# A change to a kernel

A Trainium2 kernel in raw Bass. Each change is traced through the code before it is run; then its result is given, and at the end why.

## The inputs

From the reference program:

~~~python
kernel_name = 'mk_gnn_preln_d2_gnn_r32_72d554'
~~~

The reference program's inputs, by name, type and shape:

~~~text
x: float32 [3125, 256]
src: int32 [53125]
dst: int32 [53125]
edge_attr_64: float32 [53125, 64]
L0_gnn_W1: float32 [64, 256]
L0_gnn_b1: float32 [256]
L0_gnn_W2: float32 [256, 256]
L0_gnn_b2: float32 [256]
L0_gnn_U1: float32 [512, 256]
L0_gnn_c1: float32 [256]
L0_gnn_U2: float32 [256, 256]
L0_gnn_c2: float32 [256]
L1_gnn_W_in: float32 [256, 256]
L1_gnn_b_in: float32 [256]
L1_gnn_W_out: float32 [256, 256]
L1_gnn_b_out: float32 [256]
~~~

## The kernel

This version passes the check below. Parts that the changes do not touch are left out, as marked.

~~~python
import concourse.bass as bass
from concourse import mybir
from contextlib import ExitStack
FP32 = mybir.dt.float32
FP16 = mybir.dt.float16
BF16 = mybir.dt.bfloat16
I32 = mybir.dt.int32
U32 = mybir.dt.uint32
ALU = mybir.AluOpType
ACT = mybir.ActivationFunctionType
AX = mybir.AxisListType
N_NODES = 3125
N_EDGES = 53125
# ... lines 14 to 16 left out
NT = N_NODES // P
EC = N_EDGES // P
NSTEPS = 6
EPS = 1e-5
WIN = 128
GW = 1
GRP = WIN * GW
NW = 4
TURNS = ((N_EDGES + NT * (GRP - 1)) // GRP + NW - 1) // NW
# ... lines 26 to 31 stand in the diff
Q = 25
NPATCH = N_NODES // Q
PPB = P // Q
PW = 4
KEYS = NT * Q
# ... lines 37 to 40 left out
CH = 5
# ... lines 42 to 51 left out
        self.eng, self.sem, self.n = eng, sem, 0
# ... lines 53 to 56 left out
def prepare(nc, t, x, src, dst, h_dram, ids_dram):
    with ExitStack() as ctx:
        sb = lambda n, s, d: ctx.enter_context(nc.sbuf_tensor(n, s, d))
        sem = lambda n: ctx.enter_context(nc.semaphore(n))
# ... lines 61 to 66 left out
        here = sb("here", [CHK, (N_EDGES - 1) // CHK], I32)
        after = sb("after", [CHK, (N_EDGES - 1) // CHK], I32)
        falls = sb("falls", [CHK, 1], FP32)
        fell = sb("fell", [CHK, (N_EDGES - 1) // CHK], FP32)
        bucket = sb("bucket", [P, EC], FP32)
        bucket_h = sb("bucket_h", [P, EC], FP16)
        hot = sb("hot", [P, NT, EC], FP16)
        pick = sb("pick", [P, 2 * NT - 1], FP16)
        tab = sb("tab", [NT, 4], FP32)
# ... lines 76 to 81 stand in the diff
            sem(n) for n in ("made", "prep_chain", "var_ready", "std_ready", "norm_ready", "h_ready", "h_out"))
        ids_copied = sem("ids_copied")
        ids_in, next_in, hot_made, histogram, falls_ready, groups_ready, ends_set, passed_ready, rows_set = (
            sem(n) for n in ("ids_in", "next_in", "hot_made", "histogram", "falls_ready", "groups_ready", "ends_set",
                             "passed_ready", "rows_set"))
# ... lines 87 to 90 left out
        def _(sp):
            sp.dma_start(t.dst_i[:, :], dst.rearrange("(p c) -> p c", p=P)).then_inc(ids_in, 16)
            sp.dma_start(here[:, :], dst[0:N_EDGES - 1].rearrange("(p c) -> p c", p=CHK)).then_inc(next_in, 16)
            sp.dma_start(after[:, :], dst[1:N_EDGES].rearrange("(p c) -> p c", p=CHK)).then_inc(next_in, 16)
            for k, a in enumerate((src, dst)):
                sp.dma_start(ids_dram[k:k + 1, :], a.rearrange("(o n) -> o n", o=1)).then_inc(ids_copied, 16)
# ... lines 97 to 106 left out
        def _(pool):
            pool.iota(t.cols_i[:, :], pattern=[[1, COLS]], base=0, channel_multiplier=0).then_inc(made, 1)
            pool.wait_ge(made, 1)
            pool.tensor_copy(t.cols_all[:, :], t.cols_i[:, :]).then_inc(made, 1)
            pool.tensor_copy(t.cols[:, :], t.cols_i[:, 0:128]).then_inc(made, 1)
            pool.memset(t.ident[:, :], 0.0).then_inc(made, 1)
            pool.memset(t.before[:, :], 1.0).then_inc(made, 1)
            pool.memset(t.ones[:, :], 1.0).then_inc(made, 1)
            pool.memset(t.ones_h[:, :], 1.0).then_inc(made, 1)
            pool.wait_ge(made, 7)
            pool.affine_select(out=t.ident[:, :], in_=t.ident[:, :], compare_op=ALU.not_equal, fill=1.0,
                               base=0, pattern=[[-1, 128]], channel_multiplier=1).then_inc(made, 1)
# ... lines 119 to 130 stand in the diff
                                        start=(b == 0), stop=(b == NT - 1))
            last.then_inc(histogram, 1)
            pe.wait_ge(falls_ready, 1)
            nc.tensor.matmul(ps[:, 8:9], t.ones[0:CHK, :], falls[:, :], start=True, stop=True)
# ... lines 135 to 140 stand in the diff
        @block.scalar
        def _(act):
            act.wait_ge(var_ready, 1)
            nc.scalar.activation(rstd[:, :], nmr[:, :], ACT.Sqrt).then_inc(std_ready, 1)
# ... lines 145 to 151 left out
        def _(dve):
            link = Link(dve, chain)
            v = nc.vector
            v.memset(pick[:, :], 0.0).then_inc(hot_made, 1)
# ... lines 156 to 162 stand in the diff
            link(v.tensor_scalar(bucket_h[:, :], bucket[:, :], MAGIC, None, ALU.subtract))
            for b in range(NT):
                v.tensor_scalar(hot[:, b, :], bucket_h[:, :], float(b), None, ALU.is_equal).then_inc(hot_made, 1)
            dve.wait_ge(next_in, 32)
# ... lines 167 to 183 left out
            link(v.tensor_scalar(groups, tot, GRP / 2 - 0.5, 1.0 / GRP, ALU.add, ALU.mult))
            link(v.tensor_scalar(groups, groups, MAGIC, None, ALU.add))
            v.tensor_scalar(groups, groups, MAGIC, None, ALU.subtract).then_inc(groups_ready, 1)
            dve.wait_ge(ends_set, 1)
            link(v.tensor_tensor(end, ps[0:NT, 0:1], groups, ALU.add))
            link(v.scalar_tensor_tensor(out=room, in0=groups, scalar=-float(GRP), in1=tot, op0=ALU.mult, op1=ALU.add))
            link(v.tensor_scalar(passed[:, 0, :], t.cols_all[0:NT, 0:NG], end, None, ALU.is_ge))
# ... lines 191 to 196 stand in the diff
            link(v.tensor_scalar(row_f[:, 1, :], row_f[:, 0, :], float(N_EDGES - GRP), None, ALU.min))
            link(v.tensor_tensor(t.group_first[:, :], row_f[:, 0, :], row_f[:, 1, :], ALU.subtract))
            link(v.tensor_copy(t.group_row[:, :], row_f[:, 1, :]))
            link(v.tensor_copy(t.group_bucket_i[:, :], t.group_bucket[:, :]))
            link(v.tensor_scalar(t.group_first[:, :], t.group_first[:, :], t.place[:, 0:1], FAR, ALU.is_gt, ALU.mult))
            link(v.scalar_tensor_tensor(out=t.group_first[:, :], in0=t.group_bucket[:, :], scalar=float(P),
                                        in1=t.group_first[:, :], op0=ALU.mult, op1=ALU.add))
def edge_sort(nc, t, src, attr, in_order, ids_dram):
    with ExitStack() as ctx:
        sb = lambda n, s, d: ctx.enter_context(nc.sbuf_tensor(n, s, d))
        sem = lambda n: ctx.enter_context(nc.semaphore(n))
        src_i = sb("src_i", [P, EC], I32)
        patch = sb("patch", [P, EC], FP32)
        cnt = sb("patch_cnt", [P, NPATCH], FP32)
        base = sb("base", [P, NPATCH], FP32)
        first = sb("first", [128, 2, NPATCH], FP32)
        ps = ctx.enter_context(nc.psum_tensor("ps_rank", [128, 512], FP32))
# ... lines 214 to 216 left out
        pos_i = sb("pos_i", [P, EC], I32)
        zeros = sb("zeros", [P, EC], FP32)
        attrs = sb("attrs", [P, 2, SLOT, R], FP32)
        slot_src = sb("slot_src", [P, 2, SLOT], I32)
        slot_dst = sb("slot_dst", [P, 2, SLOT], I32)
        slot_pos = sb("slot_pos", [P, 2, SLOT], I32)
        ids_in, chain, filled, passed, counted, totals, all_scattered, ids_copied = (
            sem("s_" + n) for n in ("ids_in", "chain", "filled", "passed", "counted", "totals", "all_scattered", "ids_copied"))
        attr_in = [sem("attr_in0"), sem("attr_in1")]
        scattered = [sem("scattered0"), sem("scattered1")]
        attr_v = attr.rearrange("(p c s) r -> p c s r", p=P, s=SLOT)
# ... lines 228 to 231 left out
        def _(sp):
# ... lines 233 to 236 left out
            with sp.If(sp.value_load(t.unsorted[0:1, 0:1], min_val=0, max_val=N_EDGES) > 0):
                sp.dma_start(src_i[:, :], src.rearrange("(p c) -> p c", p=P)).then_inc(ids_in, 16)
# ... lines 239 to 245 left out
                for k in range(2):
                    sp.dma_start(ids_dram[k:k + 1, :], in_order[k].rearrange("(o n) -> o n", o=1)).then_inc(ids_copied, 16)
                sp.wait_ge(ids_copied, 32)
        @block.gpsimd
        def _(pool):
            pool.memset(t.gate_cell[:, :], 0.0).then_inc(passed, 1)
            def scatter(q, turn):
                pool.wait_ge(filled, 2 * turn + q + 1)
                pool.wait_ge(passed, 2 * turn + q + 1)
                pool.tensor_tensor(t.gate_cell[:, 1:2], t.gate_cell[:, 0:1], t.gate_cell[:, 0:1], ALU.add).then_inc(passed, 1)
                for s in range(SLOT):
                    at = slot_pos[:, q, s:s + 1].bitcast(U32)
                    for to, what in zip(in_order, (slot_src[:, q, s:s + 1], slot_dst[:, q, s:s + 1], attrs[:, q, s, :])):
                        to = to if len(to.shape) == 2 else to.rearrange("(n o) -> n o", o=1)
                        pool.indirect_dma_start(out=to, out_offset=bass.IndirectOffsetOnAxis(ap=at, axis=0),
                                                in_=what, in_offset=None).then_inc(scattered[q], 16)
            with pool.If(pool.value_load(t.unsorted[0:1, 0:1], min_val=0, max_val=N_EDGES) > 0):
# ... lines 263 to 270 left out
        def _(pe):
            with pe.If(pe.value_load(t.unsorted[0:1, 0:1], min_val=0, max_val=N_EDGES) > 0):
                pe.wait_ge(counted, 1)
                nc.tensor.matmul(ps[:, 0:NPATCH], t.before[0:P, :], cnt[:, :], start=True, stop=True)
                nc.tensor.matmul(ps[:, 128:128 + NPATCH], t.ones[0:P, :], cnt[:, :], start=True, stop=True).then_inc(totals, 1)
        @block.vector
        def _(dve):
            v = nc.vector
            def fill(c, q, turn, landed):
# ... lines 280 to 282 left out
                v.tensor_copy(slot_src[:, q, :], src_i[:, bass.ds(c * SLOT, SLOT)]).then_inc(chain, 1)
                v.tensor_copy(slot_dst[:, q, :], t.dst_i[:, bass.ds(c * SLOT, SLOT)]).then_inc(chain, 1)
                v.tensor_copy(slot_pos[:, q, :], pos_i[:, bass.ds(c * SLOT, SLOT)]).then_inc(filled, 1)
            with dve.If(dve.value_load(t.unsorted[0:1, 0:1], min_val=0, max_val=N_EDGES) > 0):
# ... lines 287 to 291 left out
                link(v.tensor_scalar(patch[:, :], patch[:, :], MAGIC, None, ALU.subtract))
                n1 = link.n
                with dve.Fori(0, NPATCH) as b:
                    v.tensor_scalar(hot[:, :], patch[:, :], t.cols[0:P, bass.ds(b, 1)], None, ALU.is_equal).then_inc(chain, 1)
                    dve.wait_ge(chain, b * 2 + (n1 + 1))
                    v.tensor_reduce(cnt[:, bass.ds(b, 1)], hot[:, :], AX.X, ALU.add).then_inc(chain, 1)
# ... lines 298 to 301 left out
                link(v.tensor_copy(first[:, 1, :], ps[:, 128:128 + NPATCH]))
                link(v.tensor_tensor_scan(first[:, 0, :], t.ones[:, 0:NPATCH], first[:, 1, :], 0.0, ALU.mult, ALU.add))
                link(v.tensor_tensor(first[:, 0, :], first[:, 0, :], first[:, 1, :], ALU.subtract))
                link(v.tensor_tensor(base[:, :], ps[0:P, 0:NPATCH], first[0:P, 0, :], ALU.add))
                n2 = link.n
                with dve.Fori(0, NPATCH) as b:
                    v.tensor_scalar(hot[:, :], patch[:, :], t.cols[0:P, bass.ds(b, 1)], None, ALU.is_equal).then_inc(chain, 1)
                    dve.wait_ge(chain, b * 4 + (n2 + 1))
                    v.tensor_tensor_scan(rank[:, :], hot[:, :], zeros[:, :], base[:, bass.ds(b, 1)], ALU.add, ALU.add).then_inc(chain, 1)
# ... lines 311 to 325 left out
class Turn:
    def __init__(self, k, c, slots=2):
        self.n, self.half, self.slot = slots * k + c, k + c // slots, c % slots
def need(eng, sem, value):
    if not isinstance(value, int) or value > 0:
        eng.wait_ge(sem, value)
# ... lines 332 to 344 left out
def split_row(nc, link, t, parts, row, work):
# ... lines 346 to 348 left out
    link(v.tensor_copy(parts[:, :], row[:, :]))
    link(v.tensor_copy(hi, parts[:, :]))
    link(v.tensor_scalar(acc, hi, t.ident[0:3, 0:1], None, ALU.mult))
    link(v.tensor_tensor(rest, row[:, :], hi, ALU.subtract))
    link(v.tensor_copy(parts[:, :], rest))
    link(v.tensor_copy(hi, parts[:, :]))
    link(v.scalar_tensor_tensor(out=acc, in0=hi, scalar=t.ident[0:3, 1:2], in1=acc, op0=ALU.mult, op1=ALU.add))
    link(v.tensor_tensor(rest, rest, hi, ALU.subtract))
    link(v.scalar_tensor_tensor(out=acc, in0=rest, scalar=t.ident[0:3, 2:3], in1=acc, op0=ALU.mult, op1=ALU.add))
    link(v.tensor_copy(parts[:, :], acc))
def edge_messages(nc, t, x, h_dram, ids_dram, attr, attr_in_order, W1, b1, W2, b2):
    with ExitStack() as ctx:
        sb = lambda n, s, d: ctx.enter_context(nc.sbuf_tensor(n, s, d))
        pb = lambda n, s: ctx.enter_context(nc.psum_tensor(n, s, FP32))
        sem = lambda n: ctx.enter_context(nc.semaphore(n))
        w1 = sb("w1", [2 * R, D], FP32)
        w2 = sb("w2", [128, 2, D], FP32)
        b1c = sb("b1c", [128, 2], FP32)
        b2r = sb("b2r", [3, D], FP32)
        b2w = sb("b2w", [3, 3, D], FP32)
# ... lines 369 to 375 stand in the diff
        hid = sb("hid", [128, 2, 2, 2, 2 * WIN], FP32)
        gate = sb("gate", [128, NW, D], FP32)
        msg = sb("msg", [128, NW, D], FP32)
        msg_hi = sb("msg_hi", [128, 2, NW, D + 1], FP16)
        msg_lo = sb("msg_lo", [128, 2, NW, D], FP16)
        hot = sb("hot_dst", [128, 2, NW, 128], FP16)
        psT = pb("psT", [128, 512])
        psH = pb("psH", [128, 2, 2, 2 * WIN])
        psG = pb("psG", [128, NW, D])
        psA = pb("psA", [128, BANKS, 512])
        names = ["w_in", "b_split", "chain", "turned", "copied", "up_done", "hid_ready", "gate_done", "gate_ready",
                 "msg_ready", "high_ready", "low_ready", "ids_ready", "hot_ready", "sum_done", "sum_added", "passed"]
# ... lines 388 to 397 stand in the diff
            for odd in range(2):
                sp.dma_start(w1[odd * R:(odd + 1) * R, :], W1).then_inc(w_in, 16)
            sp.dma_start(w2[:, :, :], W2.rearrange("(m p) n -> p m n", p=128)).then_inc(w_in, 16)
            sp.dma_start(b1c[:, :], b1.rearrange("(m p) -> p m", p=128), allow_slow_non_contiguous=True).then_inc(w_in, 16)
            for r in range(3):
                sp.dma_start(b2r[r:r + 1, :], b2.rearrange("(o n) -> o n", o=1)).then_inc(w_in, 16)
            def loads(attr):
                def step(back):
                    g = back(0)
# ... lines 407 to 419 stand in the diff
            with sp.Else():
# ... lines 421 to 426 stand in the diff
                if g is None:
                    return
                need(pool, msg_ready, g.n - 1)
                pool.wait_ge(ids_ready, g.n + 1)
                pool.wait_ge(passed, g.n + 1)
                pool.tensor_tensor(t.gate_cell[:, 1:2], t.gate_cell[:, 0:1], t.gate_cell[:, 0:1], ALU.add).then_inc(passed, 1)
                for j in range(NW):
                    pool.indirect_dma_start(
                        out=hg[:, g.slot, j, :], out_offset=None, in_=h_dram[:, :],
                        in_offset=bass.IndirectOffsetOnAxis(ap=src_i[:, g.slot, j:j + 1].bitcast(U32), axis=0)
                    ).then_inc(hg_in[g.slot], 16)
# ... lines 438 to 445 stand in the diff
                    bank = j % BANKS
                    need(pe, sum_added, g.n * NW + bank_free[j])
                    nc.tensor.matmul(psA[:, bank, 0:D + 1], hot[:, g.slot, j, :], msg_hi[:, g.slot, j, :],
                                     start=True, stop=False)
                    nc.tensor.matmul(psA[:, bank, 0:D], hot[:, g.slot, j, :], msg_lo[:, g.slot, j, :],
                                     start=False, stop=True).then_inc(sum_done, 1)
            def down(g, windows):
                for j in windows:
                    for m in range(2):
                        last = nc.tensor.matmul(psG[:, j, :], hid[:, g.slot, j % 2, m, j // 2 * WIN:(j // 2 + 1) * WIN], w2[:, m, :],
                                                start=False, stop=(j % 2 == 1 and m == 1))
                return last
            def step(back):
                g = back(0)
                if g is not None:
                    pe.wait_ge(rec_in[g.slot], g.half * LOADS + LOADS)
                    need(pe, copied, g.n)
                    for pair in range(2):
                        last = nc.tensor.transpose(psT[:, pair * WIN:(pair + 1) * WIN],
                                                   at[:, g.slot, 2 * pair:2 * pair + 2, :].rearrange("p j r -> p (j r)"), t.ident[:, :])
# ... lines 466 to 472 left out
                if g is not None:
                    pe.wait_ge(copied, g.n + 1)
                    need(pe, hid_ready, g.n)
# ... lines 476 to 481 left out
                if g is not None:
                    pe.wait_ge(hid_ready, g.n + 1)
                    need(pe, gate_ready, g.n)
                    for half in range(2):
                        nc.tensor.matmul(psG[:, 2 * half:2 * half + 2, :].rearrange("p j d -> p (j d)"), t.ones_h[:, :],
# ... lines 487 to 494 left out
        def _(act):
            act.preload_act_table(ACT.Silu)
            act.wait_ge(w_in, 7 * 16)
            def step(back):
                g = back(0)
                if g is not None:
                    act.wait_ge(turned, g.n + 1)
                    need(act, up_done, g.n - 1)
                    nc.scalar.copy(rT[:, g.slot, :], psT[:, 0:2 * WIN]).then_inc(copied, 1)
                g = back(3)
                if g is not None:
                    act.wait_ge(msg_ready, g.n + 1)
                    need(act, sum_done, (g.n - 1) * NW)
                    nc.scalar.mul(msg_hi[:, g.slot, :, 0:D], msg[:, :, :], MSG_SCALE / 2).then_inc(high_ready, 1)
                g = back(1)
                if g is not None:
                    act.wait_ge(up_done, g.n + 1)
                    need(act, gate_done, g.n - 1)
# ... lines 513 to 516 left out
                if g is not None:
                    act.wait_ge(gate_done, g.n + 1)
                    need(act, msg_ready, g.n)
                    nc.scalar.activation(gate[:, :, :], psG[:, :, :], ACT.Tanh, scale=0.5).then_inc(gate_ready, 1)
# ... lines 521 to 526 left out
        def _(dve):
            link = Link(dve, chain)
            v = nc.vector
            link(v.memset(b2p[:, :, :], 0.0))
            link(v.memset(t.sums[:, :, :], 0.0))
            link(v.memset(msg_hi[:, :, :, D:D + 1], MSG_SCALE))
            dve.wait_ge(w_in, 7 * 16)
            split_row(nc, link, t, b2s, b2r, b2w)
# ... lines 535 to 540 stand in the diff
                    dve.wait_ge(sum_done, n + 1)
                    need(dve, sum_added, n)
                    at_b = t.sums[:, bass.ds(buckets[j], 1), :]
                    v.tensor_tensor(at_b, at_b, psA[0:P, j % BANKS:j % BANKS + 1, 0:D + 1], ALU.add).then_inc(sum_added, 1)
            def step(back):
                g4 = back(4)
                if g4 is not None:
                    buckets = [dve.value_load(t.group_bucket_i[0:1, bass.ds(g4.n * NW + j, 1)], min_val=0, max_val=NT - 1)
# ... lines 549 to 559 stand in the diff
                if g is not None:
                    dve.wait_ge(high_ready, g.n + 1)
                    v.scalar_tensor_tensor(out=msg_lo[:, g.slot, :, :], in0=msg[:, :, :], scalar=MSG_SCALE / 2,
                                           in1=msg_hi[:, g.slot, :, 0:D], op0=ALU.mult, op1=ALU.subtract).then_inc(low_ready, 1)
                if g4 is not None:
# ... lines 565 to 571 stand in the diff
                                    ALU.is_equal).then_inc(hot_ready, 1)
                    dve.wait_ge(gate_ready, g.n + 1)
                    dve.wait_ge(hg_in[g.slot], (g.half + 1) * (16 * NW))
                    need(dve, high_ready, g.n)
                    need(dve, low_ready, g.n)
# ... lines 577 to 579 left out
            dve.wait_ge(sum_added, NG)
def node_update(nc, t, ids_dram, U1, c1, U2, c2):
    with ExitStack() as ctx:
        sb = lambda n, s, d: ctx.enter_context(nc.sbuf_tensor(n, s, d))
        pb = lambda n, s: ctx.enter_context(nc.psum_tensor(n, s, FP32))
        sem = lambda n: ctx.enter_context(nc.semaphore(n))
# ... lines 586 to 605 left out
        def _(sp):
            sp.dma_start(u1[:, :, :], U1.rearrange("(m p) n -> p m n", p=128)).then_inc(w_in, 16)
            sp.dma_start(u2[:, :, :], U2.rearrange("(m p) n -> p m n", p=128)).then_inc(w_in, 16)
            sp.dma_start(c1c[:, :], c1.rearrange("(m p) -> p m", p=128), allow_slow_non_contiguous=True).then_inc(w_in, 16)
            for r in range(3):
                sp.dma_start(c2r[r:r + 1, :], c2.rearrange("(o n) -> o n", o=1)).then_inc(w_in, 16)
            load_patches(sp, t, (0, SHARE[0]), ids_dram, t.patches_in)
        @block.gpsimd
        def _(pool):
            def step(back):
                g = back(0)
                if g is not None:
                    need(pool, turned, g.n - 1)
                    pool.tensor_copy(cat[:, g.slot, 0, :], t.h[:, bass.ds(g.n, 1), :].rearrange("p o d -> p (o d)")).then_inc(sums_set, 1)
                    pool.tensor_copy(cat[:, g.slot, 1, :], t.sums[:, bass.ds(g.n, 1), 0:D].rearrange("p o d -> p (o d)")).then_inc(sums_set, 1)
            pipeline(pool, NT, DEPTH, step)
        @block.tensor
        def _(pe):
            pe.wait_ge(w_in, 6 * 16)
            pe.wait_ge(b_split, 1)
            def step(back):
                g = back(0)
                if g is not None:
                    pe.wait_ge(sums_set, g.n * 2 + 2)
                    need(pe, copied, g.n)
                    for m in range(4):
                        last = nc.tensor.transpose(psT[:, m, :], cat[:, g.slot, m // 2, (m % 2) * 128:(m % 2 + 1) * 128],
                                                   t.ident[0:P, 0:P])
                    last.then_inc(turned, 1)
                g = back(1)
                if g is not None:
                    pe.wait_ge(copied, g.n + 1)
                    need(pe, hid_ready, g.n)
# ... lines 639 to 644 left out
                if g is not None:
                    pe.wait_ge(hid_ready, g.n + 1)
                    need(pe, x1_ready, g.n)
# ... lines 648 to 670 left out
        def _(dve):
# ... lines 672 to 678 left out
            def step(back):
# ... lines 680 to 695 left out
                if g is not None:
                    if isinstance(g.n, int) and g.n == NT - 1:
                        dve.wait_ge(x1_ready, NT)
                    v.bn_stats(t.moments[:, bass.ds(g.n, 1), :].rearrange("p o d -> p (o d)"),
                               t.x1[:, bass.ds(g.n, 1), :].rearrange("p o d -> p (o d)")).then_inc(stats_ready, 1)
            pipeline(dve, NT, DEPTH + 1, step)
            dve.wait_ge(stats_ready, NT)
def node_input(nc, t, x1_dram, y_dram, ids_dram, Win, bin_):
    with ExitStack() as ctx:
        sb = lambda n, s, d: ctx.enter_context(nc.sbuf_tensor(n, s, d))
        pb = lambda n, s: ctx.enter_context(nc.psum_tensor(n, s, FP32))
        sem = lambda n: ctx.enter_context(nc.semaphore(n))
# ... lines 708 to 740 left out
        def _(pe):
            def step(back):
                g = back(0)
                if g is not None:
                    pe.wait_ge(h_ready, g.n + 1)
                    need(pe, copied, g.n)
                    turn_chunk(nc, psT, h2[:, g.slot, :, :], t.ident).then_inc(turned_, 1)
# ... lines 748 to 757 left out
        def _(act):
# ... lines 759 to 761 left out
            def step(back):
                g = back(0)
                if g is not None:
                    need(act, turned_, g.n - 1)
                    for n in range(CH):
                        at = bass.ds(g.n * CH + n, 1)
# ... lines 768 to 778 left out
                if g is not None:
                    act.wait_ge(y_ready, g.n + 1)
                    at = bass.ds(g.n * CH, CH)
                    for p0, p1 in PARTS:
                        act.dma_start(y_v[p0:p1, at, :], y[p0:p1, at, :]).then_inc(stored, 16)
# ... lines 784 to 787 left out
        def _(dve):
# ... lines 789 to 801 left out
            def step(back):
# ... lines 803 to 810 left out
                if g is not None:
# ... lines 812 to 817 left out
                    v.tensor_reduce(chunk_max[:, bass.ds(g.n, 1)], of_chunk, AX.XY, ALU.max, apply_absolute_value=True).then_inc(chunk_done, 1)
# ... lines 819 to 824 left out
def load_patches(eng, t, patches, ids_dram, loaded):
    with eng.Fori(*patches) as n:
        row = eng.value_load(t.patch_row[0:1, bass.ds(n, 1)], min_val=0, max_val=N_EDGES - PW * WIN)
        for k in range(2):
            eng.dma_start(t.patch_ids[:, k, bass.ds(n * PW, PW)],
                          ids_dram[k, bass.ds(row, PW * WIN)].rearrange("(p j) -> p j", j=PW)).then_inc(loaded, 16)
SHARE = (52, 87, NPATCH)
def count_edges(nc, t, y_dram, scaled_dram, pair_dram):
    with ExitStack() as ctx:
        sb = lambda n, s, d: ctx.enter_context(nc.sbuf_tensor(n, s, d))
        sem = lambda n: ctx.enter_context(nc.semaphore(n))
# ... lines 836 to 849 left out
        ps = [ctx.enter_context(nc.psum_tensor(f"ps_count{i}", [128, 2, 512], FP32)) for i in range(2)]
        chain, made, part_ready, key_ready, window_done, taken = (
            sem("c_" + n) for n in ("chain", "made", "part_ready", "key_ready", "window_done", "taken"))
# ... lines 853 to 874 left out
        def _(pool):
            pool.iota(first_i[:, :, :], pattern=[[Q, NPATCH], [0, PW]], base=0, channel_multiplier=0).then_inc(made, 1)
            pool.iota(cols_h[:, :], pattern=[[1, KEYS]], base=0, channel_multiplier=0,
                      allow_small_or_imprecise_dtypes=True).then_inc(made, 1)
            pool.memset(t.counts[:, NT * N_NODES:NT * N_NODES + 8], 0.0).then_inc(made, 1)
            pool.partition_all_reduce(t.big[:, 1:2], t.big[:, 0:1], 128, bass.bass_isa.ReduceOp.max).then_inc(max_all, 1)
            pool.wait_ge(scale_set, 1)
            for i, (c, n) in enumerate(parts):
# ... lines 883 to 892 left out
                pool.tensor_tensor(ys_rest[:, :, :], ys[:, :, :], pair[:, :, 0:HALF], ALU.subtract).then_inc(ys_left, 1)
# ... lines 894 to 927 left out
        def _(dve):
# ... lines 929 to 939 left out
            dve.wait_ge(made, 3)
# ... lines 941 to 952 left out
            v.tensor_scalar(t.scale[:, 1:2].bitcast(I32), bits(2), float(13 << 23), None, ALU.subtract).then_inc(scale_set, 1)
# ... lines 954 to 966 left out
def degrees(nc, t):
    with ExitStack() as ctx:
        sb = lambda n, s, d: ctx.enter_context(nc.sbuf_tensor(n, s, d))
        sem = lambda n: ctx.enter_context(nc.semaphore(n))
# ... lines 971 to 979 left out
        ps = ctx.enter_context(nc.psum_tensor("ps_patch", [128, 512], FP32))
# ... lines 981 to 983 left out
        def _(pool):
            pool.iota(place_i[:, :], pattern=[[-Q, PPB]], base=0, channel_multiplier=1).then_inc(place_made, 1)
# ... lines 986 to 1014 left out
def diffusion(nc, t, scaled_dram, pair_dram, d_dram):
    with ExitStack() as ctx:
        sb = lambda n, s, d: ctx.enter_context(nc.sbuf_tensor(n, s, d))
        sem = lambda n: ctx.enter_context(nc.semaphore(n))
        term = t.term
        acc = sb("acc", [P, NT, HALF], FP32)
        SL = 5
# ... lines 1022 to 1024 left out
        ps = [ctx.enter_context(nc.psum_tensor(f"ps_term{i}", [128, 512], FP32)) for i in range(SL)]
# ... lines 1026 to 1034 left out
        def steps(eng, do):
            for c in range(2):
                for i in range(NSTEPS):
                    at = (c * NSTEPS + i) * NT
# ... lines 1039 to 1074 left out
        def _(act):
            def do(c, i, g, at):
# ... lines 1077 to 1080 left out
                nc.scalar.activation(low[:, q, :], ps[q][0:P, HALF:2 * HALF], ACT.Copy,
                                     scale=t.inv_deg[:, 1, i, bass.ds(g.n, 1)]).then_inc(low_ready, 1)
                if i < NSTEPS - 1:
                    made = term[(i + 1) % 2]
                    act.wait_ge(val_ready, n + 1)
                    nc.scalar.copy(made[:, bass.ds(g.n, 1), 0:HALF], one(val[:, q, :])).then_inc(high_ready, 1)
                    act.wait_ge(rest_ready, n - c * NT + 1)
                    nc.scalar.mul(made[:, bass.ds(g.n, 1), HALF:2 * HALF], one(rest[:, q, :]), LOW).then_inc(term_ready, 1)
            steps(act, do)
        @block.vector
        def _(dve):
            v = nc.vector
            dve.sem_inc(term_ready, NT)
            def do(c, i, g, at):
                if i % 2 == 0 and isinstance(g.n, int) and g.n == 0:
                    if at > 0:
                        dve.wait_ge(val_ready, at)
# ... lines 1098 to 1107 left out
                if i < NSTEPS - 1:
                    dve.wait_ge(high_ready, n - c * NT + 1)
                    v.tensor_tensor(rest[:, q, :], val[:, q, :], term[(i + 1) % 2][:, bass.ds(g.n, 1), 0:HALF].rearrange("p o d -> p (o d)"),
                                    ALU.subtract).then_inc(rest_ready, 1)
# ... lines 1112 to 1121 left out
def gathered_diffusion(nc, t, y_dram, term_dram, d_dram, ids_dram):
    with ExitStack() as ctx:
        sb = lambda n, s, d: ctx.enter_context(nc.sbuf_tensor(n, s, d))
        sem = lambda n: ctx.enter_context(nc.semaphore(n))
        acc = sb("acc_all", [P, NT, D], FP32)
        total = sb("total", [P, NT, D], FP32)
        rows = sb("rows", [128, 2, GW, D], FP32)
# ... lines 1129 to 1131 left out
        ps = [ctx.enter_context(nc.psum_tensor(f"ps_gather{i}", [128, 512], FP32)) for i in range(2)]
        names = ["chain", "acc_in", "ids_ready", "hot_ready", "product", "added", "term_ready", "stored", "passed", "scaled", "out_done"]
        chain, acc_in, ids_ready, hot_ready, product, added, term_ready, stored, passed, scaled, out_done = (sem("e_" + n) for n in names)
# ... lines 1135 to 1140 left out
        def _(sp):
            with crowded(sp):
                sp.dma_start(acc[:, :, :], tiled(y_dram)).then_inc(acc_in, 16)
                for i in range(NSTEPS):
                    def step(back):
# ... lines 1146 to 1150 left out
                        row = sp.value_load(t.group_row[0:1, bass.ds(g.n, 1)], min_val=0, max_val=N_EDGES - GRP)
# ... lines 1152 to 1161 left out
        def _(pool):
            with crowded(pool):
                pool.memset(t.gate_cell[:, :], 0.0).then_inc(passed, 1)
                for i in range(NSTEPS):
                    def step(back):
# ... lines 1167 to 1171 left out
                        pool.wait_ge(ids_ready, n + 1)
                        if i > 0 and isinstance(g.n, int):
                            pool.wait_ge(stored, 16 * i)
                        pool.wait_ge(passed, n + 1)
                        pool.tensor_tensor(t.gate_cell[:, 1:2], t.gate_cell[:, 0:1], t.gate_cell[:, 0:1], ALU.add).then_inc(passed, 1)
                        for j in range(GW):
                            pool.indirect_dma_start(
                                out=rows[:, g.slot, j, :], out_offset=None, in_=(term_dram if i else y_dram)[:, :],
                                in_offset=bass.IndirectOffsetOnAxis(ap=idx[:, g.slot, j:j + 1].bitcast(U32), axis=0)
# ... lines 1181 to 1201 left out
        def _(dve):
            v = nc.vector
            with crowded(dve):
                for i in range(NSTEPS):
# ... lines 1206 to 1208 left out
                    def step(back):
                        g = back(0)
                        if g is not None:
                            n = g.n + i * NG
                            need(dve, rows_in[g.slot], landed(i, g))
                            dve.wait_ge(next_in[g.slot], (g.half + i * (NG // 2)) * 16 + 16)
                            v.tensor_copy(idx[:, g.slot, :], idx_next[:, g.slot, :]).then_inc(ids_ready, 1)
# ... lines 1216 to 1220 left out
                        if g is not None:
# ... lines 1222 to 1226 left out
                            v.tensor_tensor(at_b, at_b, ps[g.slot][0:P, 0:D].rearrange("p (o d) -> p o d", o=1), ALU.add).then_inc(added, 1)
                    pipeline(dve, NG, 1, step)
                    dve.wait_ge(added, (i + 1) * (NG + 1))
# ... lines 1230 to 1242 left out
        last = nc.tensor.transpose(psT[:, u // 4, (u % 4) * P:(u % 4 + 1) * P],
                                   src[:, u // 2, (u % 2) * 128:(u % 2 + 1) * 128], ident[0:P, 0:P])
# ... lines 1245 to 1255 left out
        last = nc.tensor.matmul(to, ones[0:3, 0:P], bias_parts[:, :], start=False, stop=True)
# ... lines 1257 to 1261 left out
def node_output(nc, t, x1_dram, d_dram, Wout, bout, out):
    with ExitStack() as ctx:
        sb = lambda n, s, d: ctx.enter_context(nc.sbuf_tensor(n, s, d))
        pb = lambda n, s: ctx.enter_context(nc.psum_tensor(n, s, FP32))
        sem = lambda n: ctx.enter_context(nc.semaphore(n))
# ... lines 1267 to 1281 left out
        rows = lambda a, c: a.rearrange("(c n p) d -> c p n d", n=CH, p=P)[c]
# ... lines 1283 to 1294 left out
        def _(pe):
            for c in range(NCHUNK + 1):
                if c < NCHUNK:
# ... lines 1298 to 1300 left out
                    turn_chunk(nc, psT, acc[:, c, :, :], t.ident).then_inc(turned_, 1)
# ... lines 1302 to 1334 left out
def gnn_kernel(nc, x, src, dst, attr, W1, b1, W2, b2, U1, c1, U2, c2, Win, bin_, Wout, bout, out):
    dram = lambda n, s: nc.dram_tensor(n, s, FP32).ap()
    h_dram = dram("h_nodes", [N_NODES, D])
    in_order = (nc.dram_tensor("src_in_order", [N_EDGES], I32).ap(), nc.dram_tensor("dst_in_order", [N_EDGES], I32).ap(),
                dram("attr_in_order", [N_EDGES, R]))
    ids_dram = nc.dram_tensor("edge_ids", [2, N_EDGES], I32).ap()
# ... lines 1341 to 1347 left out
    with ExitStack() as ctx:
        keep = lambda scope: (lambda n, s, d: scope.enter_context(nc.sbuf_tensor(n, s, d)))
        sb = keep(ctx)
        t.ident = sb("ident", [128, 128], FP32)
# ... lines 1352 to 1354 left out
        t.group_bucket_i = sb("group_bucket_i", [128, NG], I32)
        t.unsorted = sb("unsorted", [128, 1], I32)
# ... lines 1357 to 1359 left out
        t.crowded = sb("crowded", [128, 1], I32)
        t.patch_row = sb("patch_row", [128, NPATCH], I32)
        t.patch_ids = sb("patch_ids", [128, 2, NPATCH * PW], I32)
        t.group_row = sb("group_row", [128, NG], I32)
        t.local_of = sb("local_of", [128, NG * GW], FP32)
        t.patches_in = ctx.enter_context(nc.semaphore("patches_in"))
        t.patches_in_too = ctx.enter_context(nc.semaphore("patches_in_too"))
        with ExitStack() as nodes:
            sb = keep(nodes)
            t.before = sb("before", [128, 128], FP32)
            t.ones = sb("ones", [128, 128], FP32)
            t.place_i = sb("place_i", [128, 1], I32)
# ... lines 1372 to 1377 stand in the diff
                t.dst_f = sb("dst_f", [P, EC], FP32)
                t.cols_i = sb("cols_i", [128, COLS], I32)
                t.cols_all = sb("cols_all", [128, COLS], FP32)
                prepare(nc, t, x, src, dst, h_dram, ids_dram)
                edge_sort(nc, t, src, attr, in_order, ids_dram)
# ... lines 1383 to 1385 left out
            edge_messages(nc, t, x, h_dram, ids_dram, attr, in_order[2], W1, b1, W2, b2)
            t.moments = nodes.enter_context(nc.sbuf_tensor("moments", [P, NT, 6], FP32))
            degrees(nc, t)
            node_update(nc, t, ids_dram, U1, c1, U2, c2)
            node_input(nc, t, x1_dram, y_dram, ids_dram, Win, bin_)
        with ExitStack() as graph:
            t.counts = graph.enter_context(nc.sbuf_tensor("counts", [128, NT * N_NODES + 8], FP16))
            t.term = [graph.enter_context(nc.sbuf_tensor("term0", [P, NT, 2 * HALF], FP16))]
            count_edges(nc, t, y_dram, scaled_dram, pair_dram)
            t.term.append(graph.enter_context(nc.sbuf_tensor("term1", [P, NT, 2 * HALF], FP16)))
            diffusion(nc, t, scaled_dram, pair_dram, d_dram)
        gathered_diffusion(nc, t, y_dram, term_dram, d_dram, ids_dram)
# ... lines 1398 to 1418 left out
~~~

## The check

Each version is built for the chip and then run in the instruction-level simulator with its race detector on. The run must end, and the outputs must be finite and agree with the reference within bounds. A version can fail by a data race, a semaphore race, a deadlock, NaN or inf, wrong values, a read of memory that it has not written, or a refusal by the build. The simulator fills memory that was never written with NaN and refuses most reads of bytes that still belong to an earlier tile.

## Change 1, to the kernel above

~~~diff
--- before.py
+++ after.py
@@ -26,6 +26,8 @@
 NG = TURNS * NW
 BANKS = 3
 FAR = 4.0 * N_NODES
+IDC = 4
+IDW = NG // IDC
 CHK = 114
 SLOT = 25
 NCH = EC // SLOT
@@ -76,6 +78,8 @@
         tot, groups, end, room = (tab[:, i:i + 1] for i in range(4))
         passed = sb("passed_ends", [NT, 2, NG], FP32)
         row_f = sb("row_f", [128, 2, NG], FP32)
+        start_i = sb("start_i", [128, IDC], I32)
+        start_f = sb("start_f", [128, IDC], FP32)
         ps_hot, ps = (ctx.enter_context(nc.psum_tensor(n, [128, 512], FP32)) for n in ("ps_hot", "ps_sort"))
         ps_row = ctx.enter_context(nc.psum_tensor("ps_row", [128, 2, 512], FP32))
         made, chain, var_ready, std_ready, norm_ready, h_ready, h_out = (
@@ -119,12 +123,14 @@
             pool.affine_select(out=t.before[:, :], in_=t.before[:, :], compare_op=ALU.is_gt, fill=0.0,
                                base=0, pattern=[[1, 128]], channel_multiplier=-1).then_inc(made, 1)
             pool.iota(t.place_i[:, :], pattern=[[0, 1]], base=0, channel_multiplier=1).then_inc(made, 1)
-            pool.wait_ge(made, 10)
+            pool.iota(start_i[:, :], pattern=[[IDW * GRP, IDC]], base=0, channel_multiplier=GRP).then_inc(made, 1)
+            pool.wait_ge(made, 11)
             pool.tensor_copy(t.place[:, :], t.place_i[:, :]).then_inc(made, 1)
-            pool.wait_ge(made, 11)
+            pool.tensor_copy(start_f[:, :], start_i[:, :]).then_inc(made, 1)
+            pool.wait_ge(made, 13)
         @block.tensor
         def _(pe):
-            pe.wait_ge(made, 11)
+            pe.wait_ge(made, 13)
             for b in range(NT):
                 pe.wait_ge(hot_made, b + 2)
                 last = nc.tensor.matmul(ps_hot[0:NT, 0:EC], pick[:, NT - 1 - b:2 * NT - 1 - b], hot[:, b, :],
@@ -135,6 +141,9 @@
             pe.wait_ge(groups_ready, 1)
             nc.tensor.matmul(ps[:, 0:1], t.before[0:NT, :], groups, start=True, stop=True).then_inc(ends_set, 1)
             pe.wait_ge(passed_ready, 1)
+            for c in range(IDC):
+                nc.tensor.matmul(ps_row[0:IDW, 1, NG + c:NG + c + 1], passed[0:NT - 1, 1, c * IDW:(c + 1) * IDW], t.ones[0:NT - 1, 0:1],
+                                 start=True, stop=True)
             for k in range(2):
                 last = nc.tensor.matmul(ps_row[:, k, 0:NG], t.ones[0:NT - 1, :], passed[0:NT - 1, k, :], start=True, stop=True)
             last.then_inc(rows_set, 1)
@@ -156,7 +165,7 @@
             dve.wait_ge(hot_made, 1)
             link(v.memset(pick[:, NT - 1:NT], 1.0))
             dve.wait_ge(ids_in, 16)
-            dve.wait_ge(made, 11)
+            dve.wait_ge(made, 13)
             link(v.tensor_copy(t.dst_f[:, :], t.dst_i[:, :]))
             link(v.tensor_scalar(bucket[:, :], t.dst_f[:, :], -float(P // 2), 1.0 / P, ALU.add, ALU.mult))
             link(v.tensor_scalar(bucket[:, :], bucket[:, :], MAGIC, None, ALU.add))
@@ -191,6 +200,11 @@
             v.tensor_scalar(passed[:, 1, :], t.cols_all[0:NT, 0:NG], end, room, ALU.is_ge, ALU.mult).then_inc(passed_ready, 1)
             link(v.tensor_copy(t.unsorted[:, :], ps[:, 8:9]))
             dve.wait_ge(rows_set, 1)
+            at = start_f[0:IDW, :]
+            link(v.tensor_tensor(at, at, ps_row[0:IDW, 1, NG:NG + IDC], ALU.add))
+            link(v.tensor_scalar(at, at, float(N_EDGES - GRP), None, ALU.min))
+            link(v.tensor_copy(t.row_at[0:IDW, 0, :], at))
+            link(v.tensor_scalar(t.row_at[0:IDW, 1, :], at, float(N_EDGES), None, ALU.add))
             link(v.tensor_copy(t.group_bucket[:, :], ps_row[:, 0, 0:NG]))
             link(v.scalar_tensor_tensor(out=row_f[:, 0, :], in0=t.cols_all[:, 0:NG], scalar=float(GRP), in1=ps_row[:, 1, 0:NG],
                                         op0=ALU.mult, op1=ALU.add))
@@ -369,7 +383,9 @@
         b2s = sb("b2s", [3, D], BF16)
         b2p = sb("b2p", [128, 2, D], BF16)
         at = sb("attr_tile", [128, 2, NW, R], FP32)
-        ids = sb("ids_tile", [128, 2, 2, NW], I32)
+        raw = sb("ids_raw", [IDW, 2, IDC, WIN], I32)
+        raw_f = sb("ids_float", [IDW, 2, IDC, WIN], FP32)
+        src_of = sb("src_of", [128, NG], I32)
         src_i = sb("src_idx", [128, 2, NW], I32)
         hg = sb("hg", [128, 2, NW, D], FP32)
         rT = sb("rT", [2 * R, 2, 2 * WIN], FP32)
@@ -388,10 +404,12 @@
         (w_in, b_split, chain, turned, copied, up_done, hid_ready, gate_done, gate_ready,
          msg_ready, high_ready, low_ready, ids_ready, hot_ready, sum_done, sum_added, passed) = (sem("m_" + n) for n in names)
         rec_in = [sem("rec_in0"), sem("rec_in1")]
+        raw_in = [sem("src_raw_in"), sem("dst_raw_in")]
+        raw_floats, raw_turned, ids_set = (sem("m_" + n) for n in ("raw_floats", "raw_turned", "ids_set"))
         xh_in = sem("xh_in")
         hg_in = [sem("hg_in0"), sem("hg_in1")]
         DEPTH = 4
-        LOADS = 2 * NW * 16
+        LOADS = NW * 16
         block = ctx.enter_context(nc.Block())
         @block.sync
         def _(sp):
@@ -407,13 +425,9 @@
                     if g is None:
                         return
                     need(sp, turned, g.n - 1)
-                    need(sp, ids_ready, g.n - 1)
                     for j in range(NW):
                         row = sp.value_load(t.group_row[0:1, bass.ds(g.n * NW + j, 1)], min_val=0, max_val=N_EDGES - GRP)
-                        rows = bass.ds(row, WIN)
-                        sp.dma_start(ids[:, g.slot, :, j:j + 1], ids_dram[:, rows].rearrange("k (p o) -> p k o", o=1),
-                                     allow_slow_non_contiguous=True).then_inc(rec_in[g.slot], 16)
-                        sp.dma_start(at[:, g.slot, j, :], attr[rows, :]).then_inc(rec_in[g.slot], 16)
+                        sp.dma_start(at[:, g.slot, j, :], attr[bass.ds(row, WIN), :]).then_inc(rec_in[g.slot], 16)
                 pipeline(sp, TURNS, DEPTH, step)
             with sp.If(sp.value_load(t.unsorted[0:1, 0:1], min_val=0, max_val=N_EDGES) > 0):
                 loads(attr_in_order)
@@ -421,6 +435,11 @@
                 loads(attr)
         @block.gpsimd
         def _(pool):
+            for k in range(2):
+                for c in range(IDC):
+                    pool.indirect_dma_start(out=raw[:, k, c, :], out_offset=None, in_=ids_dram.rearrange("k (n o) -> (k n) o", o=1),
+                                            in_offset=bass.IndirectOffsetOnAxis(ap=t.row_at[0:IDW, k, c:c + 1].bitcast(U32), axis=0)
+                                            ).then_inc(raw_in[k], 16)
             pool.memset(t.gate_cell[:, :], 0.0).then_inc(passed, 1)
             def step(back):
                 g = back(0)
@@ -438,8 +457,15 @@
             pipeline(pool, TURNS, DEPTH, step)
         @block.tensor
         def _(pe):
+            for k in range(2):
+                pe.wait_ge(raw_floats, k + 1)
+                for c in range(IDC):
+                    last = nc.tensor.transpose(psG[:, 2 * k:2 * k + 2, :].rearrange("p j d -> p (j d)")[:, c * IDW:(c + 1) * IDW],
+                                               raw_f[:, k, c, :], t.ident[0:IDW, 0:IDW])
+                last.then_inc(raw_turned, 1)
             pe.wait_ge(w_in, 7 * 16)
             pe.wait_ge(b_split, 1)
+            pe.wait_ge(ids_set, 2)
             bank_free = (0, 2 - NW, 3 - NW, 1)
             def add_up(g, windows):
                 for j in windows:
@@ -535,6 +561,15 @@
             for j in range(2):
                 link(v.tensor_copy(b2p[0:3, j, :], b2s[:, :]))
             dve.sem_inc(b_split, 1)
+            for k in range(2):
+                dve.wait_ge(raw_in[k], 16 * IDC)
+                v.tensor_copy(raw_f[:, k, :, :], raw[:, k, :, :]).then_inc(raw_floats, 1)
+            dve.wait_ge(raw_turned, 1)
+            v.tensor_copy(src_of[:, :], psG[:, 0:2, :].rearrange("p j d -> p (j d)")[:, 0:NG]).then_inc(ids_set, 1)
+            dve.wait_ge(raw_turned, 2)
+            v.tensor_tensor(t.local_of[:, :], psG[:, 2:4, :].rearrange("p j d -> p (j d)")[:, 0:NG], t.group_first[:, :],
+                            ALU.subtract).then_inc(ids_set, 1)
+            dve.wait_ge(ids_set, 2)
             def add(g, windows, buckets):
                 for j in windows:
                     n = g.n * NW + j
@@ -549,11 +584,8 @@
                                for j in range(NW)]
                 g = back(0)
                 if g is not None:
-                    dve.wait_ge(rec_in[g.slot], g.half * LOADS + LOADS)
                     need(dve, hg_in[g.slot], g.half * (16 * NW))
-                    v.tensor_copy(src_i[:, g.slot, :], ids[:, g.slot, 0, :])
-                    v.tensor_tensor(t.local_of[:, bass.ds(g.n * NW, NW)], ids[:, g.slot, 1, :],
-                                    t.group_first[:, bass.ds(g.n * NW, NW)], ALU.subtract).then_inc(ids_ready, 1)
+                    v.tensor_copy(src_i[:, g.slot, :], src_of[:, bass.ds(g.n * NW, NW)]).then_inc(ids_ready, 1)
                 if g4 is not None:
                     add(g4, (0, 1), buckets)
                 g = back(3)
@@ -565,7 +597,6 @@
                     add(g4, (2, 3), buckets)
                 g = back(2)
                 if g is not None:
-                    dve.wait_ge(ids_ready, g.n + 1)
                     need(dve, sum_done, (g.n - 1) * NW)
                     v.tensor_tensor(hot[:, g.slot, :, :], t.cols[:, 0:128].rearrange("p (o c) -> p o c", o=1).to_broadcast([128, NW, 128]),
                                     t.local_of[:, bass.ds(g.n * NW, NW)].rearrange("p (j o) -> p j o", o=1).to_broadcast([128, NW, 128]),
@@ -1372,6 +1403,7 @@
             t.place = sb("place", [128, 1], FP32)
             t.group_bucket = sb("group_bucket", [128, NG], FP32)
             t.group_first = sb("group_first", [128, NG], FP32)
+            t.row_at = sb("row_at", [128, 2, IDC], I32)
             with ExitStack() as edges:
                 sb = keep(edges)
                 t.dst_i = sb("dst_i", [P, EC], I32)
~~~

### Trace

1. Hunks in order.
- Constants: `IDC = 4`, `IDW = NG // IDC`.
- `prepare`: new `start_i` and `start_f`, each [128, 4].
- Pool: one more iota and one more copy. The printed waits on `made` in PE and DVE move from 11 to 13.
- PE: four one-column matmuls into `ps_row[0:IDW, 1, NG+c]`.
- DVE: four ops produce `t.row_at` [110, 2, 4].
- `edge_messages` buffers: `ids` leaves; `raw`, `raw_f` and `src_of` arrive. New semaphores are `raw_in[2]`, `raw_floats`, `raw_turned`, `ids_set`. `LOADS` halves.
- SP: id DMAs and a `need` on `ids_ready` go.
- Pool: eight window gathers from `ids_dram`.
- PE: eight transposes into `psG`, plus a wait on `ids_set`.
- DVE: conversion, two evacuations, a shorter back(0), and one wait gone at back(2).
- `t.row_at` is allocated in the `nodes` scope.

2. Constants. `NT * P` = 3125 with `EC = N_EDGES // P` and NPATCH = 125 = NT * (P // Q), P at most 128 and EC within the 512 columns of `ps_hot`, gives P = 125, NT = 25, EC = 425. TURNS = (56300 // 128 + 3) // 4 = (439 + 3) // 4 = 110, so NG = 440 and IDW = 110. 4 * 110 = 440 leaves no remainder, and 110 partitions fit.

3. Count of `made`. iota 1; two copies 3; four memsets 7; two affine_selects 9; `place_i` 10; `start_i` 11. `pool.wait_ge(made, 11)` therefore needs every earlier op. The two copies bring 13, and PE and DVE wait for 13. Every increment is Pool's and the wait is the full sum, so no different set can meet it. Uses of `made` in omitted lines are not visible.

4. Do the new `ps_row` columns survive? `for c` writes columns 440 to 443 of the second bank with start=True. Then `ps_row[:, 1, 0:NG]` with start=True clears the bank's written bits. The Trainium skill's PSUM page says such a matmul clears bits and not data, so the sums stay readable, and nothing accumulates on them later. Column 443 is below 512. Operands are [24, 110] and [24, 1], giving [110, 1]. `rows_set` rides on the last matmul, and the TensorE page states that matmuls complete in program order, so DVE sees all six results.

5. Values of `row_at`. `start_i[p, c]` = 14080c + 128p = 128(110c + p), the `GRP * g` of group g = 110c + p. The column matmul sums `passed[b, 1, g]` over the same 24 buckets as the row form. The min at 52997 matches `row_f`. First entry: c=0, p=0, g=0. Middle: c=2, p=5, g=225, base 28800. Last: c=3, p=109, g=439. The second half adds 53125, at most 106122, exact in fp32. `at` is updated in place through `link`, as its neighbours are. `tensor_tensor` has one PSUM input only. Partitions 110 to 127 of `row_at` stay unwritten; are they read? The offset is `t.row_at[0:IDW, k, c:c + 1]`, so no.

6. Gathers. The source is viewed as [(k n), 1] with 106250 rows; the output is [110, 128] per (k, c). A row step of 1 makes the index an element offset, and 128 elements follow. For k=1 the last window is 106122 to 106249, inside the tensor; for k=0 it ends at 53124, inside the src half. Is the width mismatch (row of 1 against 128) legal? The existing gather passes all of `h_dram[:, :]` and moves one row per index, so the count moved per index cannot be the source's full shape. Whether the builder compares the row width with the output is not shown, and the Trainium skill does not say. This stays a residual risk.

7. Order of the gathers. `row_at` comes from DVE and `ids_dram` from DMAs in earlier blocks. In the unsorted branch `sp.wait_ge(ids_copied, 32)` closes the rewrite. In `prepare` the matching wait is among omitted lines; `edge_messages` already read `ids_dram` in the old form. `raw_in[k]` gets 4 * 16 = 64, and DVE waits 64, the whole sum, one semaphore per k. No partial completion can pass it.

8. Transposes. DVE converts k=0, then k=1, both before any wait on PE. PE waits `raw_floats` 1, writes `psG` windows 0-1 (one 2 KiB bank) at columns 0, 110, 220, 330 through 439, increments `raw_turned`, then does k=1 in the other bank. Input [110, 128] with identity [110, 110] gives [128, 110]; all are fp32. DVE reads the first bank after `raw_turned` 1 while PE may write the second: different banks, so no collision. The second evacuation waits for 2. `psG` is next written after PE's `wait_ge(ids_set, 2)`.

Column c*110 + w, partition p, holds the id at row(g) + p, which is what the old DMA put in `ids[p, slot, k, j]`.

9. Is there a start-up cycle? DVE waits `w_in`, which SP issues unconditionally, then does `split_row`, which needs only `t.ident`, then `b_split`, then `raw_in`. Pool issues the gathers first and waits on nothing before them. PE waits `raw_floats`, later `b_split`, already given. ACT touches `psG` only after `gate_done`. No cycle.

10. Steady loop. SP issues four DMAs per turn, 64 = `LOADS`. Turn 0: PE waits 64 on slot 0. Turn 2: 128. Turn 109: slot 1, half 54, 55 * 64 = 3520. `need(sp, turned, g.n - 1)` means the transposes of turn g-2 are finished, so both `at` and `rec_in` are safe. The removed `ids_ready` need protected only `ids`.

11. `src_i` now lacks the `rec_in` wait. At turn 2 DVE waits `hg_in[0]` 64, so turn 0's gathers, which read slot 0's indices, are done before the rewrite. Pool waits `ids_ready` 3 before its gather, and `need(pool, msg_ready, g.n - 1)` guards `hg`. The same holds at turns 55 and 109. `src_of` is closed by DVE's own wait on `ids_set` 2.

12. The removed `dve.wait_ge(ids_ready, g.n + 1)` guarded the read of `local_of` for `hot`. The whole [128, 440] is now written once, before `dve.wait_ge(ids_set, 2)`. DVE does not let same-engine order stand in for a read after a write, and this wait supplies it. Values are dst - `group_first`, as before.

13. Space and PSUM. The growth in `edge_messages` is 4096 + 4096 + 1760 - 64 bytes per partition; the wide edge buffers belong to the inner `edges` scope and the large `counts` comes later, after `nodes` closes. PSUM adds no tensor: 1 + 2 + 2 + 3 = 8 banks.

14. No ordering or value fault was found. The riskiest new access is the 128-wide gather through a one-element row view; its range closes at 106122 + 128 = 106250, and its completion at `dve.wait_ge(raw_in[k], 16 * IDC)`. A builder refusal of that form is the main alternative. The forecast is a pass.

Verdict before the run: it passes the check (chance of passing: 82 in 100).

### Result

The version passed the check. It also gave the right result on a Trainium2 chip.

## Why change 1 passed

A near version failed with a data race:

~~~text
PsumBankConflict: PSUM bank conflict (core 0): PE WRITE(ps_sort) and the earlier DVE READ(ps_sort) both use PSUM bank 1, partitions 0-31, and nothing orders them: the earlier instruction is DVE instruction #95 and engine PE is only synchronized with DVE instructions through #94.
Prior Instruction I-322 : DVE TensorCopy out=[dt.int32@unsorted_set:[[1, 128], [1, 1]]] in=[dt.float32@ps_sort_set+8:[[512, 128], [1, 1]]]  update:S[prep_chain]++1
[cut]
~~~

From that version to this one:

~~~diff
--- before.py
+++ after.py
@@ -143,5 +143,5 @@
             pe.wait_ge(passed_ready, 1)
             for c in range(IDC):
-                nc.tensor.matmul(ps[0:IDW, 16 + c:17 + c], passed[0:NT - 1, 1, c * IDW:(c + 1) * IDW], t.ones[0:NT - 1, 0:1],
+                nc.tensor.matmul(ps_row[0:IDW, 1, NG + c:NG + c + 1], passed[0:NT - 1, 1, c * IDW:(c + 1) * IDW], t.ones[0:NT - 1, 0:1],
                                  start=True, stop=True)
             for k in range(2):
@@ -202,5 +202,5 @@
             dve.wait_ge(rows_set, 1)
             at = start_f[0:IDW, :]
-            link(v.tensor_tensor(at, at, ps[0:IDW, 16:16 + IDC], ALU.add))
+            link(v.tensor_tensor(at, at, ps_row[0:IDW, 1, NG:NG + IDC], ALU.add))
             link(v.tensor_scalar(at, at, float(N_EDGES - GRP), None, ALU.min))
             link(v.tensor_copy(t.row_at[0:IDW, 0, :], at))
~~~

The easiest place to break is the PSUM home of the four new column sums. After `pe.wait_ge(passed_ready, 1)`, DVE still has one read of `ps` to do: `link(v.tensor_copy(t.unsorted[:, :], ps[:, 8:9]))`. It follows the `passed_ready` increment, and PE does not wait for it.

The near version wrote the sums to `ps[0:IDW, 16 + c:17 + c]`. Those columns are disjoint from column 8 but lie in the same bank. The message names exactly this pair: the PE write of `ps_sort` against DVE #95, the copy to `unsorted`, with PE synchronized only through #94. The rule is the PSUM page's and the message's: two engines must be ordered per bank and quadrant, not per address.

Here the target is `ps_row[0:IDW, 1, NG + c:NG + c + 1]`. `ps_row` is its own [128, 2, 512] tensor, two full banks, and the printed DVE reads of it all come after `dve.wait_ge(rows_set, 1)`. `rows_set` rides on the last matmul, and matmuls complete in order. The later start=True matmul over columns 0 to 439 clears written bits, not the data in columns 440 to 443.

The matching values on the simulator and the chip agree with this. The near version on a chip: not run.

The trace in hindsight. The forecast was right. Step 4 decided it, with `rows_set` on the last matmul and "clears bits and not data". It closed DVE's reads of `ps_row`, but never mentioned the pending `ps[:, 8:9]` read or why a bank other than that of `ps` matters, which is what the near version broke.

Recounted: 110 turns, 440 groups, `made` 13, element 106249 last, 3520 at turn 109, 8 banks.

Step 6 left open whether a one-element row view may feed 128-wide gathers; the build and both runs settle that for this form. Steps 3 and 7 rested partly on omitted lines: other uses of `made`, and the `ids_copied` wait in `prepare`.

To carry over. When a new matmul output is placed in existing PSUM, list the other engine's reads of that whole bank that come after the increment the PE waited for, even reads of unrelated columns.
